# A change to a kernel

A Trainium2 kernel in raw Bass. Each change is traced through the code before it is run; then its result is given, and at the end why.

## The reference

~~~python
import numpy as np
import jax
import jax.numpy as jnp
def _softmax(x, axis=-1):
    return jax.nn.softmax(x, axis=axis)
def _gelu(x):
    return jax.nn.gelu(x, approximate=True)
def _silu(x):
    return jax.nn.silu(x)
def _sigmoid(x):
    return jax.nn.sigmoid(x)
def _layernorm(x, axis=-1, eps=1e-05):
    m = jnp.mean(x, axis=axis, keepdims=True)
    v = jnp.var(x, axis=axis, keepdims=True)
    return (x - m) / jnp.sqrt(v + eps)
def _scatter_add(tgt, idx, src, axis=0):
    return tgt.at[idx].add(src)
def _segment_sum(src, seg, n):
    return jax.ops.segment_sum(src, seg, n)
kernel_name = 'mk_seq_postln_d1_jaxref_r8_c759ae'
def setup_inputs(seed: int=0):
    np.random.seed(seed)
    _w = jnp.asarray
    def _L0_attn_setup():
        import jax, jax.numpy as jnp
        import numpy as np
        D_MODEL = 128
        N_HEADS = 16
        WINDOW = 32
        SEQ = 512
        BATCH = 1
        NEG_INF = -1e+30
        key = jax.random.key(seed)
        ks = jax.random.split(key, 5)
        scale = 0.02
        inp = {'x': jax.random.normal(ks[0], (BATCH, SEQ, D_MODEL), jnp.float32)}
        for i, name in enumerate(['Wq', 'Wk', 'Wv', 'Wo']):
            inp[name] = jax.random.normal(ks[1 + i], (D_MODEL, D_MODEL), jnp.float32) * scale
        for name in ['bq', 'bk', 'bv', 'bo']:
            inp[name] = jnp.zeros((D_MODEL,), jnp.float32)
        return inp
    _L0_attn_in = _L0_attn_setup()
    def _L0_ffn_setup():
        import jax, jax.numpy as jnp
        import numpy as np
        B, S, D, E, F, TOP_K = (4, 256, 128, 8, 512, 2)
        key = jax.random.key(seed)
        k0, k1, k2, k3 = jax.random.split(key, 4)
        init = lambda k, shape, fan: (jax.random.normal(k, shape, jnp.float32) / np.sqrt(fan)).astype(jnp.float32)
        return {'x': jax.random.normal(k0, (B, S, D), jnp.float32), 'gate_w': init(k1, (D, E), D), 'w1': init(k2, (E, D, F), D), 'b1': jnp.zeros((E, F), jnp.float32), 'w2': init(k3, (E, F, D), F), 'b2': jnp.zeros((E, D), jnp.float32)}
    _L0_ffn_in = _L0_ffn_setup()
    _d = {'L0_attn_x': _L0_attn_in['x'], 'L0_attn_Wq': _L0_attn_in['Wq'], 'L0_attn_bq': _L0_attn_in['bq'], 'L0_attn_Wk': _L0_attn_in['Wk'], 'L0_attn_bk': _L0_attn_in['bk'], 'L0_attn_Wv': _L0_attn_in['Wv'], 'L0_attn_bv': _L0_attn_in['bv'], 'L0_attn_Wo': _L0_attn_in['Wo'], 'L0_attn_bo': _L0_attn_in['bo'], 'L0_ffn_gate_w': _L0_ffn_in['gate_w'], 'L0_ffn_w1': _L0_ffn_in['w1'], 'L0_ffn_b1': _L0_ffn_in['b1'], 'L0_ffn_w2': _L0_ffn_in['w2'], 'L0_ffn_b2': _L0_ffn_in['b2']}
    _x0 = _d['L0_attn_x']
    _d['L0_attn_x'] = jax.random.normal(jax.random.fold_in(jax.random.key(seed), 1), (32, 256, 128), dtype=_x0.dtype)
    del _x0
    return _d
def reference(L0_attn_x, L0_attn_Wq, L0_attn_bq, L0_attn_Wk, L0_attn_bk, L0_attn_Wv, L0_attn_bv, L0_attn_Wo, L0_attn_bo, L0_ffn_gate_w, L0_ffn_w1, L0_ffn_b1, L0_ffn_w2, L0_ffn_b2):
    def _L0_attn_ref(x, Wq, bq, Wk, bk, Wv, bv, Wo, bo):
        import jax, jax.numpy as jnp
        import numpy as np
        D_MODEL = 128
        N_HEADS = 16
        WINDOW = 32
        SEQ = 512
        BATCH = 1
        NEG_INF = -1e+30
        B, S, D = x.shape
        H = N_HEADS
        hd = D // H
        q = (x @ Wq + bq).reshape(B, S, H, hd).transpose(0, 2, 1, 3)
        k = (x @ Wk + bk).reshape(B, S, H, hd).transpose(0, 2, 1, 3)
        v = (x @ Wv + bv).reshape(B, S, H, hd).transpose(0, 2, 1, 3)
        scale = 1.0 / jnp.sqrt(jnp.asarray(hd, x.dtype))
        scores = jnp.einsum('bhqd,bhkd->bhqk', q, k) * scale
        i = jnp.arange(S)[:, None]
        j = jnp.arange(S)[None, :]
        allowed = (j <= i) & (i - j < WINDOW)
        scores = jnp.where(allowed, scores, NEG_INF)
        attn = jax.nn.softmax(scores, axis=-1)
        out = jnp.einsum('bhqk,bhkd->bhqd', attn, v)
        out = out.transpose(0, 2, 1, 3).reshape(B, S, D)
        return out @ Wo + bo
    def _L0_ffn_ref(x, gate_w, w1, b1, w2, b2):
        import jax, jax.numpy as jnp
        import numpy as np
        B, S, D, E, F, TOP_K = (4, 256, 128, 8, 512, 2)
        b, s, d = x.shape
        e = gate_w.shape[1]
        xf = x.reshape(-1, d)
        t = xf.shape[0]
        logits = xf @ gate_w
        top_w, top_idx = jax.lax.top_k(logits, TOP_K)
        top_w = jax.nn.softmax(top_w.astype(jnp.float32), axis=-1).astype(x.dtype)
        combine = jnp.zeros((t, e), x.dtype).at[jnp.arange(t)[:, None], top_idx].add(top_w)
        h = jax.nn.gelu(jnp.einsum('td,edf->tef', xf, w1) + b1, approximate=False)
        y = jnp.einsum('tef,efd->ted', h, w2) + b2
        out = jnp.einsum('ted,te->td', y, combine)
        return out.reshape(b, s, d)
    x = L0_attn_x
    x = _layernorm(x + _L0_attn_ref(x, L0_attn_Wq, L0_attn_bq, L0_attn_Wk, L0_attn_bk, L0_attn_Wv, L0_attn_bv, L0_attn_Wo, L0_attn_bo), axis=-1)
    x = _layernorm(x + _L0_ffn_ref(x, L0_ffn_gate_w, L0_ffn_w1, L0_ffn_b1, L0_ffn_w2, L0_ffn_b2), axis=-1)
    return x
_drawn_inputs = setup_inputs
def setup_inputs(seed=0):
    import zlib
    import numpy as np
    out = dict(_drawn_inputs(seed))
    spreads = {'L0_attn_bq': (0.0, 0.8),
     'L0_attn_bk': (0.0, 0.8),
     'L0_attn_bv': (0.0, 0.1),
     'L0_attn_bo': (0.0, 0.1),
     'L0_ffn_b1': (0.0, 0.1),
     'L0_ffn_b2': (0.0, 0.1)}
    factors = {'L0_attn_Wq': 7.801, 'L0_attn_Wk': 7.443}
    for name, (base, spread) in spreads.items():
        noise = np.random.default_rng([zlib.crc32(name.encode()), seed]).standard_normal(out[name].shape)
        drawn = base * np.exp(spread * noise) if base else spread * noise
        out[name] = jnp.asarray(drawn.astype(out[name].dtype))
    for name, factor in factors.items():
        out[name] = (out[name] * factor).astype(out[name].dtype)
    return out
~~~

## The kernel

This version passes the check below. Parts that the changes do not touch are left out, as marked.

~~~python
import numpy as np
import concourse.bass as bass
from concourse import mybir
from contextlib import ExitStack
U32, I32 = mybir.dt.uint32, mybir.dt.int32
FP32, FP16, BF16 = mybir.dt.float32, mybir.dt.float16, mybir.dt.bfloat16
ALU = mybir.AluOpType
ACT = mybir.ActivationFunctionType
AX = mybir.AxisListType
P = 128
B, S, D = 32, 256, 128
H, HD, WINDOW = 16, 8, 32
TILES = B * S // P
TPB = S // P
NJ = P // WINDOW
KEYS = 2 * WINDOW
HALF = H // 2
UP = 64.0
LIFT = 10 * float(np.log(2.0))
SCORE_SCALE = float(HD) ** -0.5 / (UP * UP)
NEG = -1e30
EPS = 1e-5
V_FLAT = [[64, 2], [32, 2], [1, 32]]
VW = HD * 4 + 1
V_DIAG = [[10 * VW, 2], [VW, 2], [1, VW - 1]]
BODY = 4
LAG_S, LAG_P, LAG_O, LAG_Y, LAG_R = 3, 4, 5, 6, 7
FILL = 3
NE, F, TOPK = 8, 512, 2
TOKENS = B * S
NT = 256
NH = NT // P
FC = F // P
REGION = TOKENS + NT
SLOTS = TOKENS * TOPK // NT + NE
ROW = 132
C_ID, C_E1 = 128, 129
NOWHERE = float((1 << 20) // TOKENS)
WUP = 256.0
BUP = 128.0
CH = 4
CHUNKS = TILES // CH
T_TOK, T_BASE, T_E, T_PAD, T_SLOT = 0, TILES, TILES + NE, TILES + 2 * NE, TILES + 4 * NE
TAB_W = T_SLOT + 2 * SLOTS
def view(ap, dims, offset=0):
    return bass.AP(tensor=ap.tensor, offset=ap.offset + offset, ap=[ap.ap[0]] + dims)
def reach(eng, sem, n):
    if not isinstance(n, int) or n > 0:
        eng.wait_ge(sem, n)
def fixed(eng, v):
    return v if isinstance(v, int) else eng.snap(v)
def live(t):
    return not isinstance(t, int) or 0 <= t < TILES
def build(nc, x, wq, wk, wv, wo, bq, bk, bv, bo, gate_w, w1, b1, w2, b2, c_ident, c_seen, c_mask, c_heads, c_tri, c_tab, out):
# ... lines 55 to 57 left out
    with ctx:
        def sb(name, shape, dt=FP32):
            return ctx.enter_context(nc.sbuf_tensor(name, shape, dt))
        def sem(name):
            return ctx.enter_context(nc.semaphore(name))
# ... lines 63 to 66 left out
        ident = sb("ident", [P, P])
# ... lines 68 to 80 left out
        Y = sb("Y", [P, TILES, D])
# ... lines 82 to 96 left out
        KB_WORDS = 2 * 2 * H * (WINDOW + S) // 2
        area = sb("area", [P, KB_WORDS])
        KB = area[:, :].bitcast(FP16).rearrange("p (b q h c) -> p b q h c", b=2, q=2, h=H)
        taken = [0]
        def late(words, pattern, dt=FP32, **sizes):
            a = area[:, taken[0]:taken[0] + words]
            taken[0] += words
            return (a if dt == FP32 else a.bitcast(dt)).rearrange(pattern, **sizes)
        v_nat = sb("v_nat", [P, 2, TPB, 2, 2, 2, 2, VW], FP16)
        VB = sb("VB", [P, 2, TPB * NJ, 2, 2, 2, VW], FP16)
        E = sb("E", [P, 2, H * KEYS])
# ... lines 108 to 122 left out
        var_eps = sb("var_eps", [P, 2, 1])
        yT = sb("yT", [P, 2, P])
        y_new = sb("y_new", [P, BODY, ROW])
        w_hi16, w_lo16 = (sb(n, [P, 2 * NE, F], FP16) for n in ("w_hi16", "w_lo16"))
        w1h, w1l = (w[:, 0:NE, :] for w in (w_hi16, w_lo16))
        w2h, w2l = (w[:, NE:2 * NE, :].rearrange("p e (c d) -> p e c d", c=FC) for w in (w_hi16, w_lo16))
        w_raw = sb("w_raw", [P, 2 * NE, F])
        wup = sb("wup", [P, 1])
        b1t = sb("b1t", [P, NE, FC])
        b2h = sb("b2h", [P, NE, D], FP16)
        b2raw = sb("b2raw", [64, NE, D])
        ones2 = sb("ones2", [P, P], FP16)
        count = sb("count", [P, NE])
# ... lines 136 to 143 left out
        expert = sb("expert", [P, SLOTS])
        expert_i = sb("expert_i", [P, SLOTS], I32)
# ... lines 146 to 149 left out
        xg = late(2 * NH * ROW, "p (b n c) -> p b n c", b=2, n=NH)
        xh, xl = (sb(n, [P, 2, NT], FP16) for n in ("xh", "xl"))
        G = late(2 * FC * NT, "p (b c t) -> p b c t", b=2, c=FC)
        Hh, Hl = (late(FC * NT, "p (b c t) -> p b c t", FP16, b=2, c=FC) for n in range(2))
        dst_f = sb("dst_f", [P, 2, NH])
        dst = sb("dst", [P, 2, NH], U32)
        zrow = sb("zrow", [P, 2, NH, D])
        zin = late(2 * TOPK * CH * D, "p (b k n d) -> p b k n d", b=2, k=TOPK, n=CH)
# ... lines 158 to 163 left out
        pS = ctx.enter_context(nc.psum_tensor("pS", [P, 2, 512], FP32))
        pT = ctx.enter_context(nc.psum_tensor("pT", [P, 2, 512], FP32))
        pO = ctx.enter_context(nc.psum_tensor("pO", [P, 2, 512], FP32))
        pC = ctx.enter_context(nc.psum_tensor("pC", [P, 512], FP32))
        pM = ctx.enter_context(nc.psum_tensor("pM", [P, 512], FP32))
        VROW = 2 * 2 * 2 * 2 * VW
        vwin = nc.dram_tensor("vwin", (2, WINDOW + S, VROW), FP16, kind="Internal").ap()
# ... lines 171 to 174 left out
        xs = nc.dram_tensor("xs", (NE * REGION + NT, ROW), FP32, kind="Internal").ap()
        zs = nc.dram_tensor("zs", (TOPK * TOKENS, D), FP32, kind="Internal").ap()
# ... lines 177 to 179 left out
        zeroed = sem("zeroed")
# ... lines 181 to 227 left out
        w_in = sem("w_in")
        w_up = sem("w_up")
        w_hi = sem("w_hi")
        w_lo = sem("w_lo")
        b2_in = sem("b2_in")
        b2_done = sem("b2_done")
# ... lines 234 to 240 left out
        exp2_done = sem("exp2_done")
        padpos_done = sem("padpos_done")
        wts_done = sem("wts_done")
        xg_in = [sem("xg_in_even"), sem("xg_in_odd")]
        xgT_full = sem("xgT_full")
        xh_done = sem("xh_done")
        xl_done = sem("xl_done")
        h_full = sem("h_full")
        gelu_done = sem("gelu_done")
        hh_done = sem("hh_done")
        hl_done = sem("hl_done")
        z_full = sem("z_full")
# ... lines 253 to 256 left out
        zs_out = [sem("zs_out_even"), sem("zs_out_odd")]
# ... lines 258 to 268 left out
        def steps(eng, step, peel=0):
            for s in range(FILL * BODY):
                step(s // BODY, s % BODY)
            with eng.Fori(FILL, TILES // BODY - peel) as i:
                for u in range(BODY):
                    step(i, u)
            for s in range(TILES - peel * BODY, TILES + LAG_R + 1):
                step(s // BODY, s % BODY)
        def in_steps(s):
            return not isinstance(s, int) or 0 <= s < SLOTS
        def in_chunks(c):
            return not isinstance(c, int) or 0 <= c < CHUNKS
        def by_twos(eng, step, total):
            for i in range(FILL):
                for u in range(2):
                    step(i, u)
            with eng.Fori(FILL, total // 2) as i:
                for u in range(2):
                    step(i, u)
            for u in range(2):
                step(total // 2, u)
            step(total // 2 + 1, 0)
        def expert_steps(eng, step):
            by_twos(eng, step, SLOTS)
        def chunk_steps(eng, step):
            by_twos(eng, step, CHUNKS)
        @block.sync
        def _(sp):
# ... lines 297 to 308 left out
            def load_x(s, p):
                sp.dma_start(xin[:, 2 * p:2 * p + 2, :], xt_dram[:, bass.ds(s, 2), :]).then_inc(x_in[p], 16)
            load_x(0, 0)
            sp.dma_start(b1t[:, :, :], b1).then_inc(w_in, 16)
            for n, w in enumerate((w1, w2)):
                for e in range(0, NE, 2):
                    sp.dma_start(w_raw[:, n * NE + e:n * NE + e + 2, :], w[:, e:e + 2, :]).then_inc(w_in, 16)
            sp.wait_ge(zeroed, 12 + 5)
            for row in (0, 32):
                sp.dma_start(b2raw[row:row + 1, :, :], b2.rearrange("(a e) d -> a e d", a=1)).then_inc(b2_in, 16)
            for p in range(2):
                sp.dma_start(vwin[p, 0:WINDOW, :], VB[0:WINDOW, 0, 0:2, :, :, :, :]).then_inc(vpad_out, 16)
            sp.wait_ge(vpad_out, 32)
            for n in range(NH):
                sp.dma_start(xs[NE * REGION + n * P:NE * REGION + (n + 1) * P, :], padrow[:, :]).then_inc(tail_out, 16)
            def step(i, u):
                s, b, p = BODY * i + u, 2 * i + u // 2, u // 2
                if u % 2 == 0:
                    x_next = fixed(sp, s + 2)
                    if live(s) and live(s + 2):
                        reach(sp, xc_done, s)
                        load_x(x_next, 1 - p)
                    if live(s - 2):
                        reach(sp, vwin_out[1 - p], 16 * (i + (u - 2) // BODY + 1))
                        for par in range(2):
                            src = view(vwin[1 - p, 0:2 * WINDOW, par * VROW // 2:(par + 1) * VROW // 2], [[WINDOW * VROW, TPB * NJ], [1, VROW // 2]])
                            sp.dma_start(VB[64 * par:64 * par + 64, 1 - p, :, :, :, :, :], src).then_inc(v_in[1 - p], 16)
                elif live(s):
                    reach(sp, c_lo, 2 * b + 1)
                    for h in range(H):
                        r = slice(h * HD, (h + 1) * HD)
                        sp.dma_start(KB[r, p, :, h, WINDOW:], k_nat[r, p, :, :]).then_inc(kb_in[p], 16)
                    reach(sp, c_lo, 2 * b + 2)
                    sp.dma_start(vwin[p, WINDOW:, :].rearrange("(n t) c -> t n c", n=TPB),
                                 v_nat[:, p, :, :, :, :, :, :].rearrange("t n a b c d e -> t n (a b c d e)")).then_inc(vwin_out[p], 16)
            steps(sp, step, peel=1)
            for n in range(BODY):
                sp.wait_ge(rows_out[n], 2 * 16 * CHUNKS)
            sp.wait_ge(pads_out, 16 * NH * NE)
            sp.wait_ge(tail_out, 16 * NH)
            sp.wait_ge(table_done, 1)
            def load_rows(i, u):
                s = 2 * i + u
                if in_steps(s):
                    row = sp.value_load(start_i[0:1, bass.ds(s, 1)], min_val=0, max_val=NE * REGION)
                    reach(sp, dstf_done, s - 1)
                    sp.dma_start(xg[:, u, :, :], xs[bass.ds(row, NT), :].rearrange("(n p) c -> p n c", p=P)).then_inc(xg_in[u], 16)
            expert_steps(sp, load_rows)
            for n in range(2):
                sp.wait_ge(zs_out[n], 16 * NH * SLOTS // 2)
            zs_t = zs.rearrange("(k t p) d -> p k t d", k=TOPK, p=P)
            def chunk(i, u):
                c = 2 * i + u
                if in_chunks(c):
                    at = fixed(sp, c * CH)
                    reach(sp, z2_done, CH * (c - 1))
                    for k in range(TOPK):
                        sp.dma_start(zin[:, u, k, :, :], zs_t[:, k, bass.ds(at, CH), :]).then_inc(z_in[u], 16)
                if in_chunks(c - 2):
                    at = fixed(sp, (c - 2) * CH)
                    reach(sp, yout_done, c - 1)
                    sp.dma_start(out_t[:, bass.ds(at, CH), :], yout[:, u, :, :]).then_inc(yout_out[u], 16)
            chunk_steps(sp, chunk)
            for n in range(2):
                sp.wait_ge(yout_out[n], 16 * CHUNKS // 2)
        @block.gpsimd
        def _(pool):
            pool.memset(KB[:, :, :, :, :], 0.0).then_inc(zeroed, 1)
            pool.memset(v_nat[:, :, :, :, :, :, :, :], 0.0).then_inc(zeroed, 1)
            pool.memset(VB[0:WINDOW, 0, :, :, :, :, :], 0.0).then_inc(zeroed, 1)
            pool.memset(shift[:, :, :], 0.0).then_inc(zeroed, 1)
            pool.memset(ones_row[:, :], 1.0).then_inc(zeroed, 1)
            pool.memset(y_new[:, :, :], 0.0).then_inc(zeroed, 1)
            pool.memset(padrow[:, :], 0.0).then_inc(zeroed, 1)
            pool.memset(neg_half[:, :], -0.5).then_inc(zeroed, 1)
            pool.memset(wup[:, :], WUP).then_inc(zeroed, 1)
            pool.memset(b2h[:, :, :], 0.0).then_inc(zeroed, 1)
            pool.memset(b2raw[:, :, :], 0.0).then_inc(zeroed, 1)
            pool.memset(eps[:, :], EPS).then_inc(zeroed, 1)
            pool.wait_ge(zeroed, 12)
            pool.memset(padrow[:, C_ID:C_ID + 1], NOWHERE).then_inc(zeroed, 1)
            for par in range(2):
                for p in range(2):
                    pool.memset(v_nat[:, p, :, par, 0, par, :, VW - 1], UP).then_inc(zeroed, 1)
            pool.wait_ge(bias_done, 1)
            def split_weights(k):
                n = bass.ds(k, 1)
                flat = lambda w: w[:, n, :].rearrange("p a f -> p (a f)")
                nc.gpsimd.tensor_tensor(flat(w_raw), flat(w_raw), view(wup[:, :], [[0, F]]), ALU.mult).then_inc(w_up, 1)
                reach(pool, w_up, k + 1)
                nc.gpsimd.tensor_copy(flat(w_hi16), flat(w_raw)).then_inc(w_hi, 1)
                reach(pool, w_hi, k + 1)
                nc.gpsimd.tensor_tensor(flat(w_lo16), flat(w_raw), flat(w_hi16), ALU.subtract).then_inc(w_lo, 1)
            def step(i, u):
                s, tO, tR = BODY * i + u, BODY * i + u - LAG_O, BODY * i + u - LAG_R
                if live(s):
                    reach(pool, x_in[u // 2], 16 * (i + 1))
                    reach(pool, c_full, 3 * (2 * i + u // 2) + 1)
                if live(tR):
                    reach(pool, ycopy_done, tR + 1)
                    reach(pool, pos_done, tR + 1)
                if live(s):
                    nc.gpsimd.tensor_tensor(Y[:, bass.ds(s, 1), :].rearrange("p a d -> p (a d)"), xin[:, u, :], out_bias[:, :],
                                            ALU.add).then_inc(xc_done, 1)
                if live(tR):
                    slot = (u - LAG_R) % BODY
                    for k in range(TOPK):
                        nc.gpsimd.indirect_dma_start(xs, bass.IndirectOffsetOnAxis(ap=pos[:, slot, k:k + 1], axis=0),
                                                     y_new[:, slot, :], None).then_inc(rows_out[slot], 16)
                if live(tO):
                    q, slot = (u - LAG_O) % 2, (u - LAG_O) % BODY
                    reach(pool, mv_done, tO + 1)
                    nc.gpsimd.tensor_tensor(var_eps[:, q, :], mv[:, q, 1:2], eps[:, :], ALU.add).then_inc(var_done, 1)
                    reach(pool, var_done, tO + 1)
                    nc.gpsimd.tensor_tensor(rstd[:, q, :], var_eps[:, q, :], neg_half[:, :], ALU.pow).then_inc(rstd_done, 1)
                    reach(pool, y_done, tO + 1)
                    nc.gpsimd.tensor_copy(Y[:, bass.ds(tO, 1), :].rearrange("p a d -> p (a d)"), y_new[:, slot, 0:D])
                    nc.gpsimd.tensor_copy(y_new[:, slot, C_ID:C_ID + 1], tab[:, bass.ds(T_TOK + tO, 1)]).then_inc(ycopy_done, 1)
            for s in range(FILL * BODY):
                step(s // BODY, s % BODY)
            pool.wait_ge(w_in, 16 * (1 + NE))
            with pool.Fori(FILL, FILL + NE) as i:
                for u in range(BODY):
                    step(i, u)
                    if u % 2:
                        split_weights((i - FILL) * 2 + u // 2)
            with pool.Fori(FILL + NE, TILES // BODY) as i:
                for u in range(BODY):
                    step(i, u)
# ... lines 438 to 441 left out
                for e in range(NE):
                    nc.gpsimd.indirect_dma_start(xs, bass.IndirectOffsetOnAxis(ap=padpos[:, n, e:e + 1], axis=0), padrow[:, :], None)\
                      .then_inc(pads_out, 16)
            def scatter(i, u):
                j = 2 * i + u
                if in_steps(j):
                    reach(pool, dst_done, j + 1)
                    reach(pool, z_done, j + 1)
                    reach(pool, turn_done, j)
                    nc.gpsimd.tensor_tensor(turn[:, :], neg_half[:, :], neg_half[:, :], ALU.mult).then_inc(turn_done, 1)
                    for n in range(NH):
                        nc.gpsimd.indirect_dma_start(zs, bass.IndirectOffsetOnAxis(ap=dst[:, u, n:n + 1], axis=0), zrow[:, u, n, :], None,
                                                     bounds_check=TOPK * TOKENS - 1, oob_is_err=False).then_inc(zs_out[u], 16)
            for u in range(2):
                scatter(0, u)
            with pool.Fori(1, SLOTS // 2) as i:
                for u in range(2):
                    scatter(i, u)
            def root(i, u):
                c = 2 * i + u - 1
                w = 1 - u
                if in_chunks(c):
                    reach(pool, mv2_done, c + 1)
                    nc.gpsimd.tensor_tensor(var2[:, w, :], mv2[:, w, :, 1], view(eps[:, :], [[0, CH]]), ALU.add).then_inc(var2_done, 1)
                    reach(pool, var2_done, c + 1)
                    nc.gpsimd.tensor_tensor(rstd2[:, w, :], var2[:, w, :], view(neg_half[:, :], [[0, CH]]), ALU.pow).then_inc(rstd2_done, 1)
            chunk_steps(pool, root)
        @block.scalar
        def _(act):
            act.wait_ge(consts_in, 16 * 15)
            for w in (Wq[:, :], Wk[:, :], Wv[:, :], qb[:, :], kb[:, :]):
                nc.scalar.mul(w, w, UP).then_inc(weights_scaled, 1)
            act.wait_ge(setup_mm, 1)
            nc.scalar.copy(out_bias[:, :], pM[:, 0:128]).then_inc(bias_done, 1)
            def step(i, u):
                s, b, p = BODY * i + u, 2 * i + u // 2, u // 2
                tS, tP, tY, tO = s - LAG_S, s - LAG_P, s - LAG_Y, s - LAG_O
                if live(tY):
                    reach(act, yT_full, tY + 1)
                    nc.scalar.copy(yT[:, (u - LAG_Y) % 2, :], m_yT).then_inc(yT_done, 1)
                if live(s):
                    if u % 2 == 0:
                        reach(act, c_full, 3 * b + 1)
                        nc.scalar.copy(xT[:, p, :], pC[:, 0:S]).then_inc(c_hi, 1)
                    else:
                        reach(act, c_full, 3 * b + 3)
                        reach(act, vwin_out[p], 16 * i)
                        for n in range(TPB):
                            last = nc.scalar.copy(view(v_nat[:, p, n, 0, 0, 0, 0, :], V_DIAG), view(pC[:, n * D:(n + 1) * D], V_FLAT))
                        last.then_inc(c_hi, 1)
                if live(tP):
                    reach(act, probsT_full, tP + 1)
                    nc.scalar.copy(PTh[:, (u - LAG_P) % 2, :, :, :].rearrange("p a b c -> p (a b c)"), pT[:, :, :].rearrange("p a b -> p (a b)")).then_inc(probsT_hi, 1)
                if live(tS):
                    reach(act, shiftT_full, tS + 1)
                    nc.scalar.copy(shiftT[:, (u - LAG_S) % 2, :], m_shift).then_inc(shiftT_done, 1)
                if live(tS):
                    reach(act, shifted, tS + 1)
                    nc.scalar.activation(E[:, (u - LAG_S) % 2, :], pS[:, :, :], ACT.Exp, scale=SCORE_SCALE).then_inc(exp_done, 1)
                if live(s):
                    if u % 2 == 0:
                        reach(act, c_full, 3 * b + 2)
                        nc.scalar.activation(q_hi[:, p, :], pC[:, 0:S], ACT.Identity, bias=qb[:, :])
                        nc.scalar.activation(k_nat[:, p, 0, :], pC[:, S:2 * S], ACT.Identity, bias=kb[:, :]).then_inc(c_hi, 1)
            steps(act, step)
            act.wait_ge(diff_done, 1)
            nc.scalar.activation(wtmp[:, 1, :], wtmp[:, 0, :], ACT.Exp).then_inc(exp2_done, 1)
            act.wait_ge(table_done, 1)
            def expert(i, u):
                s = 2 * i + u
                if in_steps(s):
                    reach(act, xgT_full, s + 1)
                    nc.scalar.mul(xh[:, u, :], pC[:, 0:NT], UP).then_inc(xh_done, 1)
                z, v = s - 3, 1 - u
                if in_steps(z):
                    reach(act, z_full, z + 1)
                    reach(act, zs_out[v], 16 * NH * (i - 1 if u else i - 2))
                    nc.scalar.mul(zrow[:, v, :, :].rearrange("p n d -> p (n d)"), pO[:, v, 0:NH * D], 1 / (UP * WUP)).then_inc(z_done, 1)
                g, w = s - 1, 1 - u
                if in_steps(g):
                    e = act.value_load(expert_i[0:1, bass.ds(g, 1)], min_val=0, max_val=NE - 1)
                    bank = (pS, pT)[w]
                    for half in range(2):
                        reach(act, h_full, 2 * g + half + 1)
                        reach(act, hl_done, 2 * (g - 2) + half + 1)
                        for k in range(2):
                            c = 2 * half + k
                            last = nc.scalar.activation(G[:, w, c, :], bank[:, half, k * NT:(k + 1) * NT], ACT.Gelu, scale=1 / (UP * WUP),
                                                        bias=b1t[:, bass.ds(e, 1), c])
                        last.then_inc(gelu_done, 1)
            expert_steps(act, expert)
        @block.vector
        def _(dve):
            dve.wait_ge(consts_in, 16 * 15)
            nc.vector.tensor_copy(ident[:, :], stage[:, 0:128]).then_inc(tables_cast, 1)
            nc.vector.tensor_copy(ident16[:, :], stage[:, 0:128]).then_inc(tables_cast, 1)
            nc.vector.tensor_copy(seen[:, :, :], stage[:, 128:384]).then_inc(tables_cast, 1)
            nc.vector.tensor_copy(mask[:, :, :], view(stage[:, 384:448], [[0, HALF], [1, KEYS]])).then_inc(tables_cast, 1)
            nc.vector.tensor_copy(tri[:, :], stage[:, 464:592]).then_inc(tables_cast, 1)
            nc.vector.memset(ones_f[:, :], 1.0)
            nc.vector.memset(ones16[:, :], 1.0).then_inc(tables_cast, 1)
            nc.vector.memset(seen16[:, :, :], 0.0).then_inc(tables_cast, 1)
            nc.vector.tensor_copy(heads[:, :, :], view(stage[:, 448:464], [[1, H], [0, KEYS]])).then_inc(tables_cast, 1)
            dve.wait_ge(zeroed, 12 + 5)
            dve.wait_ge(b2_in, 32)
            nc.vector.memset(ones2[:, :], UP * WUP / BUP)
# ... lines 548 to 650 left out
            def then(ins):
                made[0] += 1
                ins.then_inc(table, 1)
                dve.wait_ge(table, made[0])
# ... lines 655 to 669 left out
            then(nc.vector.tensor_tensor(start_f[:, 1, :], start_f[:, 0, :], tab[:, T_SLOT + SLOTS:T_SLOT + 2 * SLOTS], ALU.add))
            nc.vector.tensor_scalar(start_i[:, :], start_f[:, 1, :], float(NE * REGION), None, ALU.min).then_inc(table_done, 1)
            nc.vector.tensor_tensor(wtmp[:, 0, :], vals[:, :, 1], vals[:, :, 0], ALU.subtract).then_inc(diff_done, 1)
            dve.wait_ge(exp2_done, 1)
            then(nc.vector.tensor_scalar(wtmp[:, 2, :], wtmp[:, 1, :], 1.0, None, ALU.add))
            then(nc.vector.reciprocal(wts[:, :, 0], wtmp[:, 2, :]))
            then(nc.vector.tensor_tensor(wts[:, :, 1], wtmp[:, 1, :], wts[:, :, 0], ALU.mult))
            def expert_low(i, u):
                s = 2 * i + u
                if in_steps(s):
                    reach(dve, xgT_full, s + 1)
                    reach(dve, dst_done, s - 1)
                    nc.vector.scalar_tensor_tensor(out=dst_f[:, u, :], in0=xg[:, u, :, C_E1], scalar=expert[:, bass.ds(s, 1)],
                                                   in1=xg[:, u, :, C_ID], op0=ALU.not_equal, op1=ALU.add).then_inc(dstf_done, 1)
                    reach(dve, xh_done, s + 1)
                    nc.vector.scalar_tensor_tensor(out=xl[:, u, :], in0=pC[:, 0:NT], scalar=UP, in1=xh[:, u, :],
                                                   op0=ALU.mult, op1=ALU.subtract).then_inc(xl_done, 1)
                g, w = s - 1, 1 - u
                if in_steps(g):
                    for half in range(2):
                        hs = slice(2 * half, 2 * half + 2)
                        reach(dve, gelu_done, 2 * g + half + 1)
                        reach(dve, z_full, g - 1)
                        nc.vector.tensor_scalar(Hh[:, w, hs, :], G[:, w, hs, :], UP, None, ALU.mult).then_inc(hh_done, 1)
                        reach(dve, hh_done, 2 * g + half + 1)
                        nc.vector.scalar_tensor_tensor(out=Hl[:, w, hs, :], in0=G[:, w, hs, :], scalar=UP, in1=Hh[:, w, hs, :],
                                                       op0=ALU.mult, op1=ALU.subtract).then_inc(hl_done, 1)
                    reach(dve, zs_out[w], 16 * NH * (i if u else i - 1))
                    reach(dve, dstf_done, g + 1)
                    nc.vector.tensor_scalar(dst[:, w, :], dst_f[:, w, :], float(TOKENS), None, ALU.mult).then_inc(dst_done, 1)
            expert_steps(dve, expert_low)
            def combine(i, u):
                c = 2 * i + u
                if in_chunks(c):
                    reach(dve, z_in[u], 32 * (i + 1))
                    reach(dve, yout_done, c - 1)
                    for n in range(CH):
                        t = c * CH + n
                        nc.vector.scalar_tensor_tensor(out=zsum[:, u, n, :], in0=zin[:, u, 0, n, :], scalar=wts[:, bass.ds(t, 1), 0],
                                                       in1=Y[:, bass.ds(t, 1), :].rearrange("p a d -> p (a d)"),
                                                       op0=ALU.mult, op1=ALU.add).then_inc(z1_done, 1)
                    for n in range(CH):
                        t = c * CH + n
# ... lines 713 to 733 left out
        def _(pe):
# ... lines 735 to 836 left out
            pe.wait_ge(lg_done, TILES)
            nc.tensor.matmul(pM[:, 0:NE], ones16[:, :], seen16[:, (TILES - 1) % 2, :], start=True, stop=True).then_inc(count_full, 1)
            pe.wait_ge(table_done, 1)
            pe.wait_ge(w_lo, 2 * NE)
            pe.wait_ge(b2_done, 2)
            def expert(i, u):
                s = 2 * i + u
                if in_steps(s):
                    reach(pe, xg_in[u], 16 * (i + 1))
                    reach(pe, xl_done, s)
                    for n in range(NH):
                        last = nc.tensor.transpose(pC[:, n * P:(n + 1) * P], xg[:, u, n, 0:D], ident[:, :])
                    last.then_inc(xgT_full, 1)
                g, w = s - 1, 1 - u
                if in_steps(g):
                    e = pe.value_load(expert_i[0:1, bass.ds(g, 1)], min_val=0, max_val=NE - 1)
                    bank = (pS, pT)[w]
                    reach(pe, xl_done, g + 1)
                    reach(pe, gelu_done, 2 * (g - 1))
                    for c in range(FC):
                        o = bank[:, c // 2, (c % 2) * NT:(c % 2 + 1) * NT]
                        for m, (wt, xp) in enumerate(((w1h, xh), (w1h, xl), (w1l, xh))):
                            last = nc.tensor.matmul(o, wt[:, bass.ds(e, 1), c * P:(c + 1) * P].rearrange("p a f -> p (a f)"), xp[:, w, :],
                                                    start=m == 0, stop=m == 2)
                        if c % 2:
                            last.then_inc(h_full, 1)
                z = s - 2
                if in_steps(z):
                    e = pe.value_load(expert_i[0:1, bass.ds(z, 1)], min_val=0, max_val=NE - 1)
                    reach(pe, hl_done, 2 * z + 2)
                    reach(pe, z_done, z - 1)
                    for n in range(NH):
                        o = pO[:, u, n * D:(n + 1) * D]
                        nc.tensor.matmul(o, ones2[:, :], b2h[:, bass.ds(e, 1), :].rearrange("p a d -> p (a d)"), start=True, stop=False)
                        for c in range(FC):
                            for hp, wt in ((Hh, w2h), (Hh, w2l), (Hl, w2h)):
                                last = nc.tensor.matmul(o, hp[:, u, c, n * P:(n + 1) * P],
                                                        wt[:, bass.ds(e, 1), c, :].rearrange("p a d -> p (a d)"),
                                                        start=False, stop=(c == FC - 1 and wt is w2h and hp is Hl))
                    last.then_inc(z_full, 1)
            expert_steps(pe, expert)
def constants():
    seen = np.zeros((P, 2, P), np.float32)
    for c in range(P):
        seen[c % WINDOW, :, c] = 1
    seen[WINDOW, 0, 0:WINDOW] = 1
    mask = np.zeros((P, KEYS), np.float32)
    q, k = np.arange(WINDOW)[:, None], np.arange(KEYS)[None, :]
    ago = q + WINDOW - k
    mask[:WINDOW] = np.where((ago >= 0) & (ago < WINDOW), 0, NEG)
    mask[WINDOW, :WINDOW] = NEG
    heads = np.zeros((P, H), np.float32)
    for h in range(H):
        heads[h, h] = heads[32 + h, h] = 1
    t, e, r = np.arange(TILES), np.arange(NE), np.arange(P)[:, None]
    wide = lambda v: np.broadcast_to(np.asarray(v, np.float32), (P, len(v)))
    steps = np.arange(SLOTS)
    tab = np.concatenate([(t[None] * P + r) / TOKENS, wide(e * REGION), wide(e), e[None] * REGION + r, e[None] * REGION + P + r,
                          wide(steps), wide(steps * NT)], 1).astype(np.float32)
    return {"tri": np.triu(np.ones((P, P), np.float32), 1), "tab": tab, "ident": np.eye(P, dtype=np.float32), "seen": seen.reshape(P, -1), "mask": mask, "heads": heads}
def kernel(**inputs):
# ... lines 898 to 911 left out
    args = [nc.dram_tensor(k, v.shape, mybir.dt.from_np(v.dtype), kind="ExternalInput").ap() for k, v in arrays.items()]
    args.append(nc.dram_tensor("out", (B, S, D), FP32, kind="ExternalOutput").ap())
# ... lines 914 to 917 left out
~~~

## The check

Each version is built for the chip and then run in the instruction-level simulator with its race detector on. The run must end, and the outputs must be finite and agree with the reference within bounds. A version can fail by a data race, a semaphore race, a deadlock, NaN or inf, wrong values, a read of memory that it has not written, or a refusal by the build. The simulator fills memory that was never written with NaN and refuses most reads of bytes that still belong to an earlier tile. The race detector takes semaphore waits and drains, with what follows from them, as order. Queue order serves between TensorE's matmuls and transposes, except in the row-tile case below; on another engine it does not order a compute instruction's write after an earlier compute instruction's read, whatever the distance. It also counts as data races, when nothing orders them, two engines on one PSUM bank and 32-partition quadrant, reads included; two matmuls from different row tiles of one tiling mode into one bank and quadrant; and two Pool instructions in which different Q7 cores both read or both write the same 16 partitions, the cores being counted from each operand's start partition. A wait on an engine's compute instruction covers its earlier compute instructions. Most reads of SBUF or PSUM bytes last written under another tensor's name are refused, padding included.

## Change 1, to the kernel above

~~~diff
--- before.py
+++ after.py
@@ -32,13 +32,15 @@
 NH = NT // P
 FC = F // P
 REGION = TOKENS + NT
-SLOTS = TOKENS * TOPK // NT + NE
+SLOTS = TOKENS * TOPK // NT + NE - 1
 ROW = 132
 C_ID, C_E1 = 128, 129
 NOWHERE = float((1 << 20) // TOKENS)
 WUP = 256.0
 BUP = 128.0
 CH = 4
+W_B1, W_B2, W_ALL = 4 * F, 4 * F + 2 * FC, 4 * F + 2 * FC + D
+WBUFS = 3
 CHUNKS = TILES // CH
 T_TOK, T_BASE, T_E, T_PAD, T_SLOT = 0, TILES, TILES + NE, TILES + 2 * NE, TILES + 4 * NE
 TAB_W = T_SLOT + 2 * SLOTS
@@ -123,13 +125,12 @@
         var_eps = sb("var_eps", [P, 2, 1])
         yT = sb("yT", [P, 2, P])
         y_new = sb("y_new", [P, BODY, ROW])
-        w_hi16, w_lo16 = (sb(n, [P, 2 * NE, F], FP16) for n in ("w_hi16", "w_lo16"))
-        w1h, w1l = (w[:, 0:NE, :] for w in (w_hi16, w_lo16))
-        w2h, w2l = (w[:, NE:2 * NE, :].rearrange("p e (c d) -> p e c d", c=FC) for w in (w_hi16, w_lo16))
+        wall32 = sb("wall", [P, NE * W_ALL // 2])
+        wall = wall32[:, :].bitcast(FP16).rearrange("p (e c) -> p e c", e=NE)
+        b1_all = wall32[:, :].rearrange("p (e c) -> p e c", e=NE)[:, :, W_B1 // 2:W_B2 // 2]
         w_raw = sb("w_raw", [P, 2 * NE, F])
         wup = sb("wup", [P, 1])
-        b1t = sb("b1t", [P, NE, FC])
-        b2h = sb("b2h", [P, NE, D], FP16)
+        b2h = wall[:, :, W_B2:W_ALL]
         b2raw = sb("b2raw", [64, NE, D])
         ones2 = sb("ones2", [P, P], FP16)
         count = sb("count", [P, NE])
@@ -151,6 +152,11 @@
         xh, xl = (sb(n, [P, 2, NT], FP16) for n in ("xh", "xl"))
         G = late(2 * FC * NT, "p (b c t) -> p b c t", b=2, c=FC)
         Hh, Hl = (late(FC * NT, "p (b c t) -> p b c t", FP16, b=2, c=FC) for n in range(2))
+        before_combine = taken[0]
+        wbuf32 = late(WBUFS * W_ALL // 2, "p (b c) -> p b c", b=WBUFS)
+        wbuf = wbuf32.rearrange("p b c -> p (b c)").bitcast(FP16).rearrange("p (b c) -> p b c", b=WBUFS)
+        b1_now = wbuf32[:, :, W_B1 // 2:W_B2 // 2]
+        taken[0] = before_combine
         dst_f = sb("dst_f", [P, 2, NH])
         dst = sb("dst", [P, 2, NH], U32)
         zrow = sb("zrow", [P, 2, NH, D])
@@ -241,6 +247,7 @@
         exp2_done = sem("exp2_done")
         padpos_done = sem("padpos_done")
         wts_done = sem("wts_done")
+        wb_in = [sem(f"wb_in_{n}") for n in range(WBUFS)]
         xg_in = [sem("xg_in_even"), sem("xg_in_odd")]
         xgT_full = sem("xgT_full")
         xh_done = sem("xh_done")
@@ -288,8 +295,9 @@
             for u in range(2):
                 step(total // 2, u)
             step(total // 2 + 1, 0)
-        def expert_steps(eng, step):
-            by_twos(eng, step, SLOTS)
+        def expert_steps(step):
+            for s in range(SLOTS + 3):
+                step(s)
         def chunk_steps(eng, step):
             by_twos(eng, step, CHUNKS)
         @block.sync
@@ -309,7 +317,7 @@
             def load_x(s, p):
                 sp.dma_start(xin[:, 2 * p:2 * p + 2, :], xt_dram[:, bass.ds(s, 2), :]).then_inc(x_in[p], 16)
             load_x(0, 0)
-            sp.dma_start(b1t[:, :, :], b1).then_inc(w_in, 16)
+            sp.dma_start(b1_all, b1).then_inc(w_in, 16)
             for n, w in enumerate((w1, w2)):
                 for e in range(0, NE, 2):
                     sp.dma_start(w_raw[:, n * NE + e:n * NE + e + 2, :], w[:, e:e + 2, :]).then_inc(w_in, 16)
@@ -347,15 +355,24 @@
             sp.wait_ge(pads_out, 16 * NH * NE)
             sp.wait_ge(tail_out, 16 * NH)
             sp.wait_ge(table_done, 1)
-            def load_rows(i, u):
-                s = 2 * i + u
+            sp.wait_ge(w_lo, 2 * NE)
+            sp.wait_ge(b2_done, 2)
+            def load_rows(s):
                 if in_steps(s):
-                    row = sp.value_load(start_i[0:1, bass.ds(s, 1)], min_val=0, max_val=NE * REGION)
+                    row = sp.value_load(start_i[0:1, s:s + 1], min_val=0, max_val=NE * REGION)
                     reach(sp, dstf_done, s - 1)
-                    sp.dma_start(xg[:, u, :, :], xs[bass.ds(row, NT), :].rearrange("(n p) c -> p n c", p=P)).then_inc(xg_in[u], 16)
-            expert_steps(sp, load_rows)
+                    sp.dma_start(xg[:, s % 2, :, :], xs[bass.ds(row, NT), :].rearrange("(n p) c -> p n c", p=P)).then_inc(xg_in[s % 2], 16)
+            def load_weights(s):
+                if in_steps(s):
+                    e = sp.value_load(expert_i[0:1, s:s + 1], min_val=0, max_val=NE - 1)
+                    reach(sp, z_full, s - WBUFS + 1)
+                    sp.dma_start(wbuf[:, s % WBUFS, :], wall[:, bass.ds(e, 1), :].rearrange("p a c -> p (a c)")).then_inc(wb_in[s % WBUFS], 16)
+            load_rows(0)
+            for s in range(SLOTS):
+                load_rows(s + 1)
+                load_weights(s)
             for n in range(2):
-                sp.wait_ge(zs_out[n], 16 * NH * SLOTS // 2)
+                sp.wait_ge(zs_out[n], 16 * NH * ((SLOTS + 1 - n) // 2))
             zs_t = zs.rearrange("(k t p) d -> p k t d", k=TOPK, p=P)
             def chunk(i, u):
                 c = 2 * i + u
@@ -382,7 +399,7 @@
             pool.memset(padrow[:, :], 0.0).then_inc(zeroed, 1)
             pool.memset(neg_half[:, :], -0.5).then_inc(zeroed, 1)
             pool.memset(wup[:, :], WUP).then_inc(zeroed, 1)
-            pool.memset(b2h[:, :, :], 0.0).then_inc(zeroed, 1)
+            pool.memset(b2h, 0.0).then_inc(zeroed, 1)
             pool.memset(b2raw[:, :, :], 0.0).then_inc(zeroed, 1)
             pool.memset(eps[:, :], EPS).then_inc(zeroed, 1)
             pool.wait_ge(zeroed, 12)
@@ -391,14 +408,15 @@
                 for p in range(2):
                     pool.memset(v_nat[:, p, :, par, 0, par, :, VW - 1], UP).then_inc(zeroed, 1)
             pool.wait_ge(bias_done, 1)
-            def split_weights(k):
-                n = bass.ds(k, 1)
-                flat = lambda w: w[:, n, :].rearrange("p a f -> p (a f)")
-                nc.gpsimd.tensor_tensor(flat(w_raw), flat(w_raw), view(wup[:, :], [[0, F]]), ALU.mult).then_inc(w_up, 1)
+            def split_weights(e, n):
+                raw = w_raw[:, bass.ds(e + n * NE, 1), :].rearrange("p a f -> p (a f)")
+                hi, lo = (wall[:, bass.ds(e, 1), (2 * n + m) * F:(2 * n + m + 1) * F].rearrange("p a f -> p (a f)") for m in range(2))
+                k = 2 * e + n
+                nc.gpsimd.tensor_tensor(raw, raw, view(wup[:, :], [[0, F]]), ALU.mult).then_inc(w_up, 1)
                 reach(pool, w_up, k + 1)
-                nc.gpsimd.tensor_copy(flat(w_hi16), flat(w_raw)).then_inc(w_hi, 1)
+                nc.gpsimd.tensor_copy(hi, raw).then_inc(w_hi, 1)
                 reach(pool, w_hi, k + 1)
-                nc.gpsimd.tensor_tensor(flat(w_lo16), flat(w_raw), flat(w_hi16), ALU.subtract).then_inc(w_lo, 1)
+                nc.gpsimd.tensor_tensor(lo, raw, hi, ALU.subtract).then_inc(w_lo, 1)
             def step(i, u):
                 s, tO, tR = BODY * i + u, BODY * i + u - LAG_O, BODY * i + u - LAG_R
                 if live(s):
@@ -431,7 +449,7 @@
                 for u in range(BODY):
                     step(i, u)
                     if u % 2:
-                        split_weights((i - FILL) * 2 + u // 2)
+                        split_weights(i - FILL, u // 2)
             with pool.Fori(FILL + NE, TILES // BODY) as i:
                 for u in range(BODY):
                     step(i, u)
@@ -442,9 +460,9 @@
                 for e in range(NE):
                     nc.gpsimd.indirect_dma_start(xs, bass.IndirectOffsetOnAxis(ap=padpos[:, n, e:e + 1], axis=0), padrow[:, :], None)\
                       .then_inc(pads_out, 16)
-            def scatter(i, u):
-                j = 2 * i + u
+            def scatter(j):
                 if in_steps(j):
+                    u = j % 2
                     reach(pool, dst_done, j + 1)
                     reach(pool, z_done, j + 1)
                     reach(pool, turn_done, j)
@@ -452,11 +470,7 @@
                     for n in range(NH):
                         nc.gpsimd.indirect_dma_start(zs, bass.IndirectOffsetOnAxis(ap=dst[:, u, n:n + 1], axis=0), zrow[:, u, n, :], None,
                                                      bounds_check=TOPK * TOKENS - 1, oob_is_err=False).then_inc(zs_out[u], 16)
-            for u in range(2):
-                scatter(0, u)
-            with pool.Fori(1, SLOTS // 2) as i:
-                for u in range(2):
-                    scatter(i, u)
+            expert_steps(scatter)
             def root(i, u):
                 c = 2 * i + u - 1
                 w = 1 - u
@@ -507,29 +521,29 @@
             act.wait_ge(diff_done, 1)
             nc.scalar.activation(wtmp[:, 1, :], wtmp[:, 0, :], ACT.Exp).then_inc(exp2_done, 1)
             act.wait_ge(table_done, 1)
-            def expert(i, u):
-                s = 2 * i + u
+            def expert(s):
                 if in_steps(s):
                     reach(act, xgT_full, s + 1)
-                    nc.scalar.mul(xh[:, u, :], pC[:, 0:NT], UP).then_inc(xh_done, 1)
-                z, v = s - 3, 1 - u
+                    nc.scalar.mul(xh[:, s % 2, :], pC[:, 0:NT], UP).then_inc(xh_done, 1)
+                z = s - 3
                 if in_steps(z):
+                    v = z % 2
                     reach(act, z_full, z + 1)
-                    reach(act, zs_out[v], 16 * NH * (i - 1 if u else i - 2))
+                    reach(act, zs_out[v], 16 * NH * (z // 2))
                     nc.scalar.mul(zrow[:, v, :, :].rearrange("p n d -> p (n d)"), pO[:, v, 0:NH * D], 1 / (UP * WUP)).then_inc(z_done, 1)
-                g, w = s - 1, 1 - u
+                g = s - 1
                 if in_steps(g):
-                    e = act.value_load(expert_i[0:1, bass.ds(g, 1)], min_val=0, max_val=NE - 1)
+                    w = g % 2
                     bank = (pS, pT)[w]
+                    reach(act, hl_done, g - 1)
                     for half in range(2):
                         reach(act, h_full, 2 * g + half + 1)
-                        reach(act, hl_done, 2 * (g - 2) + half + 1)
                         for k in range(2):
                             c = 2 * half + k
                             last = nc.scalar.activation(G[:, w, c, :], bank[:, half, k * NT:(k + 1) * NT], ACT.Gelu, scale=1 / (UP * WUP),
-                                                        bias=b1t[:, bass.ds(e, 1), c])
-                        last.then_inc(gelu_done, 1)
-            expert_steps(act, expert)
+                                                        bias=b1_now[:, g % WBUFS, c:c + 1])
+                    last.then_inc(gelu_done, 1)
+            expert_steps(expert)
         @block.vector
         def _(dve):
             dve.wait_ge(consts_in, 16 * 15)
@@ -674,30 +688,30 @@
             then(nc.vector.tensor_scalar(wtmp[:, 2, :], wtmp[:, 1, :], 1.0, None, ALU.add))
             then(nc.vector.reciprocal(wts[:, :, 0], wtmp[:, 2, :]))
             then(nc.vector.tensor_tensor(wts[:, :, 1], wtmp[:, 1, :], wts[:, :, 0], ALU.mult))
-            def expert_low(i, u):
-                s = 2 * i + u
+            def expert_low(s):
                 if in_steps(s):
+                    u = s % 2
                     reach(dve, xgT_full, s + 1)
                     reach(dve, dst_done, s - 1)
-                    nc.vector.scalar_tensor_tensor(out=dst_f[:, u, :], in0=xg[:, u, :, C_E1], scalar=expert[:, bass.ds(s, 1)],
+                    nc.vector.scalar_tensor_tensor(out=dst_f[:, u, :], in0=xg[:, u, :, C_E1], scalar=expert[:, s:s + 1],
                                                    in1=xg[:, u, :, C_ID], op0=ALU.not_equal, op1=ALU.add).then_inc(dstf_done, 1)
                     reach(dve, xh_done, s + 1)
                     nc.vector.scalar_tensor_tensor(out=xl[:, u, :], in0=pC[:, 0:NT], scalar=UP, in1=xh[:, u, :],
                                                    op0=ALU.mult, op1=ALU.subtract).then_inc(xl_done, 1)
-                g, w = s - 1, 1 - u
+                g = s - 1
                 if in_steps(g):
-                    for half in range(2):
-                        hs = slice(2 * half, 2 * half + 2)
-                        reach(dve, gelu_done, 2 * g + half + 1)
-                        reach(dve, z_full, g - 1)
-                        nc.vector.tensor_scalar(Hh[:, w, hs, :], G[:, w, hs, :], UP, None, ALU.mult).then_inc(hh_done, 1)
-                        reach(dve, hh_done, 2 * g + half + 1)
-                        nc.vector.scalar_tensor_tensor(out=Hl[:, w, hs, :], in0=G[:, w, hs, :], scalar=UP, in1=Hh[:, w, hs, :],
-                                                       op0=ALU.mult, op1=ALU.subtract).then_inc(hl_done, 1)
-                    reach(dve, zs_out[w], 16 * NH * (i if u else i - 1))
+                    w = g % 2
+                    flat = lambda h: h[:, w, :, :].rearrange("p c t -> p (c t)")
+                    reach(dve, gelu_done, g + 1)
+                    reach(dve, z_full, g - 1)
+                    nc.vector.tensor_scalar(flat(Hh), flat(G), UP, None, ALU.mult).then_inc(hh_done, 1)
+                    reach(dve, hh_done, g + 1)
+                    nc.vector.scalar_tensor_tensor(out=flat(Hl), in0=flat(G), scalar=UP, in1=flat(Hh),
+                                                   op0=ALU.mult, op1=ALU.subtract).then_inc(hl_done, 1)
+                    reach(dve, zs_out[w], 16 * NH * (g // 2))
                     reach(dve, dstf_done, g + 1)
                     nc.vector.tensor_scalar(dst[:, w, :], dst_f[:, w, :], float(TOKENS), None, ALU.mult).then_inc(dst_done, 1)
-            expert_steps(dve, expert_low)
+            expert_steps(expert_low)
             def combine(i, u):
                 c = 2 * i + u
                 if in_chunks(c):
@@ -837,44 +851,42 @@
             pe.wait_ge(lg_done, TILES)
             nc.tensor.matmul(pM[:, 0:NE], ones16[:, :], seen16[:, (TILES - 1) % 2, :], start=True, stop=True).then_inc(count_full, 1)
             pe.wait_ge(table_done, 1)
-            pe.wait_ge(w_lo, 2 * NE)
-            pe.wait_ge(b2_done, 2)
-            def expert(i, u):
-                s = 2 * i + u
+            def expert(s):
                 if in_steps(s):
-                    reach(pe, xg_in[u], 16 * (i + 1))
+                    reach(pe, xg_in[s % 2], 16 * (s // 2 + 1))
                     reach(pe, xl_done, s)
                     for n in range(NH):
-                        last = nc.tensor.transpose(pC[:, n * P:(n + 1) * P], xg[:, u, n, 0:D], ident[:, :])
+                        last = nc.tensor.transpose(pC[:, n * P:(n + 1) * P], xg[:, s % 2, n, 0:D], ident[:, :])
                     last.then_inc(xgT_full, 1)
-                g, w = s - 1, 1 - u
+                g = s - 1
                 if in_steps(g):
-                    e = pe.value_load(expert_i[0:1, bass.ds(g, 1)], min_val=0, max_val=NE - 1)
+                    w = g % 2
                     bank = (pS, pT)[w]
+                    wts1 = wbuf[:, g % WBUFS, 0:2 * F].rearrange("p (m f) -> p m f", m=2)
+                    reach(pe, wb_in[g % WBUFS], 16 * (g // WBUFS + 1))
                     reach(pe, xl_done, g + 1)
-                    reach(pe, gelu_done, 2 * (g - 1))
+                    reach(pe, gelu_done, g - 1)
                     for c in range(FC):
                         o = bank[:, c // 2, (c % 2) * NT:(c % 2 + 1) * NT]
-                        for m, (wt, xp) in enumerate(((w1h, xh), (w1h, xl), (w1l, xh))):
-                            last = nc.tensor.matmul(o, wt[:, bass.ds(e, 1), c * P:(c + 1) * P].rearrange("p a f -> p (a f)"), xp[:, w, :],
-                                                    start=m == 0, stop=m == 2)
+                        for m, (part, xp) in enumerate(((0, xh), (0, xl), (1, xh))):
+                            last = nc.tensor.matmul(o, wts1[:, part, c * P:(c + 1) * P], xp[:, w, :], start=m == 0, stop=m == 2)
                         if c % 2:
                             last.then_inc(h_full, 1)
                 z = s - 2
                 if in_steps(z):
-                    e = pe.value_load(expert_i[0:1, bass.ds(z, 1)], min_val=0, max_val=NE - 1)
-                    reach(pe, hl_done, 2 * z + 2)
+                    u = z % 2
+                    wts2 = wbuf[:, z % WBUFS, 2 * F:4 * F].rearrange("p (m c d) -> p m c d", m=2, c=FC)
+                    reach(pe, hl_done, z + 1)
                     reach(pe, z_done, z - 1)
                     for n in range(NH):
                         o = pO[:, u, n * D:(n + 1) * D]
-                        nc.tensor.matmul(o, ones2[:, :], b2h[:, bass.ds(e, 1), :].rearrange("p a d -> p (a d)"), start=True, stop=False)
+                        nc.tensor.matmul(o, ones2[:, :], wbuf[:, z % WBUFS, W_B2:W_ALL], start=True, stop=False)
                         for c in range(FC):
-                            for hp, wt in ((Hh, w2h), (Hh, w2l), (Hl, w2h)):
-                                last = nc.tensor.matmul(o, hp[:, u, c, n * P:(n + 1) * P],
-                                                        wt[:, bass.ds(e, 1), c, :].rearrange("p a d -> p (a d)"),
-                                                        start=False, stop=(c == FC - 1 and wt is w2h and hp is Hl))
+                            for hp, part in ((Hh, 0), (Hh, 1), (Hl, 0)):
+                                last = nc.tensor.matmul(o, hp[:, u, c, n * P:(n + 1) * P], wts2[:, part, c, :],
+                                                        start=False, stop=(c == FC - 1 and part == 0 and hp is Hl))
                     last.then_inc(z_full, 1)
-            expert_steps(pe, expert)
+            expert_steps(expert)
 def constants():
     seen = np.zeros((P, 2, P), np.float32)
     for c in range(P):
~~~

### Trace

1. Hunks in order.
   - Constants: `SLOTS` 72 → 71. New `W_B1` = 2048, `W_B2` = 2056, `W_ALL` = 2184, `WBUFS` = 3.
   - SBUF: `w_hi16`, `w_lo16`, `b1t` and `b2h` become slices of one tensor `wall`.
   - `late`: `wbuf32` is placed over the later `zin` words, and `taken[0]` is then reset.
   - Semaphores: three `wb_in`.
   - `expert_steps` is unrolled over `SLOTS + 3` = 74 steps.
   - sync: b1 goes to `b1_all`. Waits on `w_lo` and `b2_done` move here from PE. `load_weights` is added, and the final `zs_out` counts change.
   - gpsimd: `split_weights(e, n)` writes `wall`, and `scatter(j)` is unrolled.
   - scalar: one `gelu_done` per slot, bias from `b1_now`, and a single `hl_done` wait.
   - vector: the two halves are merged.
   - PE: weights come from `wbuf`; `value_load` is removed.

2. Are 71 slots enough? Eight counts summing to 16384, each rounded up to 256, fill at most floor((16384 + 8·255)/256) = 71 slots. Yes. `TAB_W` and `steps` both follow `SLOTS`. The code that fills `expert_i` is left out, but its sizes are written with the constant where visible.

3. Space. Removed per partition: 2·16·512·2 = 32768 B, plus 128 B (`b1t`) and 2048 B (`b2h`), total 34944. `wall` takes 8·1092·4 = 34944. No growth. In `area`, `KB_WORDS` = 2·2·16·288/2 = 9216. `xg` 528 + `G` 2048 + `Hh`, `Hl` 2048 = 4624 words, and `wbuf32` 3276 brings this to 7900. It fits.

4. Layout of `wall`. n=0 writes high at 0:512 and low at 512:1024; n=1 writes 1024:1536 and 1536:2048. b1 takes words 1024:1028, which are halves 2048:2056, four fp32 values. b2 takes 2056:2184. Every column is written. `wts1` reads 0:1024 as (m f), and `wts2` reads 1024:2048 as (m c d), where raw row `e + n * NE` is w2 for n=1. These match. The b1 byte offset 4096 and row pitch 4368 are multiples of 4, so the fp32 bias operand is aligned.

5. Splits. `i - FILL` runs 0..7; u=1 gives n=0 and u=3 gives n=1. k = 2e+n counts 0..15, so `reach(pool, w_up, k + 1)` matches program order. `w_in` still totals 9 DMAs, and `pool.wait_ge(w_in, 16 * (1 + NE))` covers b1. Pool's `w_lo` therefore carries b1's arrival to sync.

6. Is `wall` complete before sync copies it? `sp.wait_ge(w_lo, 2 * NE)` covers the earlier `w_hi` copies and the b1 load. `sp.wait_ge(b2_done, 2)` covers b2; its producer lines are left out. The zero rows of b2h beyond the 64 rows of `b2raw` come from `pool.memset(b2h, 0.0)`, earlier on pool. `ones2` was ordered to PE through the removed `b2_done` wait. Now PE waits on `table_done`, later on the same vector engine, so that closes.

7. Is KB still read when `wbuf` is first written? Sync waits `table_done`, and PE's `count_full` follows all PE work. The vector lines that consume `count_full` are left out. `xg` already relied on the same point for the same tensor. The name is `area` in both uses.

8. The `wbuf` ring. Slot s overwrites s−3 after `reach(sp, z_full, s - WBUFS + 1)`, that is z_full ≥ s−2, so z = s−3 is finished. Its `hl_done` and `gelu_done` chain also ends the bias reads. s=0..2 need no wait; s=3 waits 1; s=70 waits 68. PE waits `16 * (g // WBUFS + 1)`: g=0 16, g=3 32, g=70 (70%3=1, 70//3=23) 384. Slots 1, 4, …, 70 number 24, and 24·16 = 384. A second DMA on one semaphore is issued only after PE consumed the first, so no partial counts mix.

9. Bias read on scalar. It waits `h_full` 2g+1, which PE raises after its own `wb_in` wait. That gives order. The operand is [P,1] fp32.

10. Could the new order in sync deadlock? Its sequence is rows 0, rows 1, weights 0, rows 2, weights 1, rows 3, weights 2, rows 4, weights 3. Rows 2 needs `dstf_done` 1, from vector step 0. Rows 4 needs 3, from vector step 2, which follows g=0 in step 1: that needs gelu 1, PE g=0 and weights 0, already issued. Weights 3 needs z_full 1 from PE step 2, which needs rows 2 and weights 1. In general weights s needs PE step s−1, which uses rows s−1 and weights s−2, both issued. Rows s+1 needs vector step s−1, whose predecessor uses g=s−3. At the end, weights 70 needs z_full 68 from PE step 69. No cycle.

11. Merged counts. Gelu for g writes `G[w]` after `reach(act, hl_done, g - 1)`, so g−2 is consumed. PE writes the bank pair after gelu_done ≥ g−1. Vector waits gelu_done g+1, z_full ≥ g−1 before `Hh`, then its own hh_done g+1 before `Hl`. PE z waits hl_done z+1. Each count is one per slot; `h_full` stays two per slot, with `2 * g + half + 1`. The two halves are different PSUM banks, so PE on half 1 and scalar on half 0 do not collide.

12. `xh`, `xl` and pC. Scalar writes `xh[:, s % 2]` after xgT_full s+1, which PE raises behind the g=s−2 matmuls. Transposes of s wait xl_done s, after both readers of pC. Unchanged order.

13. Scatter. `zs_out[v]` ≥ 32·(z//2): z=2 gives 32, z=70 gives 1120. Final waits are 16·2·36 for even slots and 16·2·35 for odd, matching 36 and 35 slots. Pool's excess steps 71..73 do nothing.

14. `zin`, `zsum` and `yout` over `wbuf`. Sync loads `zin` after both final `zs_out` waits. These follow z_done for every slot, thus z_full 71 and all gelu reads. The words are free. Vector's combine outputs follow `z_in`.

15. Is the weight copy itself legal? It is SBUF to SBUF on sync with equal dtype, 4368 contiguous bytes on 128 partitions, and a run-time offset only inside the row. The Trainium skill notes that entry 0 of the DGE table is the SBUF base, so such an address is expressible. The copy views b1's fp32 bits as fp16; about one low half in 32 has an all-ones exponent. Would a NaN test on copied data trip? The bytes are written and the copy does not compute with them, but whether the simulator tests a DMA's elements by dtype is not shown. This stays open.

16. Unrolling adds 142 `value_load` calls on sync, each with a short life. The old code already unrolled several outside its loops. Register handling depends on lines of `kernel` that are left out. PE and scalar lose theirs.

17. Weighing. No printed line gives a certain fault. The riskiest new access is `wbuf` reuse, closed by `reach(sp, z_full, s - WBUFS + 1)`. Open risks are the fp16 view of b1 (NaN on the way) and register use on sync (build refusal). The forecast is a pass.

Verdict before the run: it passes the check (chance of passing: 69 in 100).

### Result

The version produced NaN or inf.

~~~text
NonfiniteError: wall has 21 nan elements, 0.007512019230769231%
~~~

## Trying a fix

Step 15 left this open. The message's `wall` is the DMA's source: 21 of 128·2184 = 279552 elements is 0.007512 %, one expert's slab. The 512 low halves of `b1` suggest about 16. The copy needs the fp32 view, in which finite fp16 pairs cannot form NaN.

~~~diff
--- before.py
+++ after.py
@@ -367,5 +367,6 @@
                     e = sp.value_load(expert_i[0:1, s:s + 1], min_val=0, max_val=NE - 1)
                     reach(sp, z_full, s - WBUFS + 1)
-                    sp.dma_start(wbuf[:, s % WBUFS, :], wall[:, bass.ds(e, 1), :].rearrange("p a c -> p (a c)")).then_inc(wb_in[s % WBUFS], 16)
+                    slab = wall32[:, :].rearrange("p (e c) -> p e c", e=NE)[:, bass.ds(e, 1), :]
+                    sp.dma_start(wbuf32[:, s % WBUFS, :], slab.rearrange("p a c -> p (a c)")).then_inc(wb_in[s % WBUFS], 16)
             load_rows(0)
             for s in range(SLOTS):
~~~

Both sides now move 1092 fp32 words per partition, the same 4368 bytes. The bias words are finite fp32, and an all-ones fp32 exponent would need a high fp16 half with an all-ones exponent, which finite weights lack. Counts, waits and space stay the same. The run stopped at this copy, so a later fault in the expert loop or register use on sync could still show; the traced orders favour a pass. Chance of passing: 83 in 100.

The patched version passed the check.

The run confirms that the fp32 view passes and that no second fault that the check reports lay behind the NaN; the patched version was not run on a chip. Each version is built before it is run, and the failing version had already run, so a refusal by the build over registers on sync was no longer open when the try named it. The patch moves the same bytes with the same waits, so it quiets the check and gives up nothing. "The run stopped at this copy" is an inference: the message names `wall` and no instruction. Keeping `b1t` separate would also keep the fp32 words out of the fp16 view (not run), at the cost of part of the packing.

## Why change 1 failed

The failing message and the passing repair together point to the rule: the simulator tests what a DMA reads in the dtype of its view. Before the change, `b1t` was an fp32 tensor of its own, so no fp16 view covered its bytes.

The patch satisfies the checker and repairs no data: source and destination dtypes were already equal, so the copy cast nothing. On a chip the failing version's bytes should be right (not run).

The trace in hindsight. Step 15 found the place and the arithmetic. It then left the question open because "whether the simulator tests a DMA's elements by dtype is not shown", and step 17 ranked a pass above it. Its sentence "The riskiest new access is `wbuf` reuse" was false: that reuse was ordered, and the copy's view of `wall` was what failed.

It weighed "the copy does not compute with them" as a reason for safety. The check, however, also fails a version on NaN or inf, and step 17 itself lists "NaN on the way" among its open risks.

The count was not carried through. With 512 low halves per expert, a slice free of NaN is practically excluded, so the real doubt was how the checker views a copy.

Steps 2, 8 and 13 hold on recount: 71 slots, 24 loads for slot 1 of the ring, and `zs_out` of 36 and 35 slots. So do the 7900 words that step 3 adds up from the printed lines. The 142 of step 16 is the new total of `value_load` calls in sync's expert stage: the old code had eight there, so 134 are added. The register doubt of step 16 named no fault, and the patched version unrolls `value_load` in the same way.

To carry over. When a DMA copies bytes through a view of another float dtype than they were written in, as here fp32 data packed among fp16 data, check which dtype the copy's view gives to each byte, and count the bit patterns that this dtype reads as NaN. This simulator rejects them even where nothing computes with them.
